# A change to a kernel

A Trainium2 kernel in raw Bass. Each change is traced through the code before it is run; then its result is given, and at the end why.

## The inputs

The reference program's inputs, by name, type and shape:

~~~text
x: float32 [4, 512, 512]
ctx_512: float32 [4, 512, 128]
L0_xattn_W_k: float32 [128, 128]
L0_xattn_b_k: float32 [128]
L0_xattn_ln_gamma: float32 [512]
L0_xattn_ln_beta: float32 [512]
L0_ffn_Wg: float32 [8, 512]
L0_ffn_W1: float32 [8, 352, 512]
L0_ffn_W2: float32 [8, 352, 512]
L0_ffn_W3: float32 [8, 512, 352]
~~~

## The kernel

This version passes the check below. Parts that the changes do not touch are left out, as marked.

~~~python
from contextlib import ExitStack
import numpy as np
import concourse.bass as bass
from concourse import mybir
ALU = mybir.AluOpType
ACT = mybir.ActivationFunctionType
F32, F16, BF16, I32, U32 = mybir.dt.float32, mybir.dt.float16, mybir.dt.bfloat16, mybir.dt.int32, mybir.dt.uint32
AX = mybir.AxisListType
P = 128
B, N, D = 4, 512, 512
C = 128
E, H = 8, 352
T = B * N
TPB = N // P
G = T // P
DC = D // P
HCH = [(0, 128), (128, 128), (256, 96)]
HC = len(HCH)
TOPK = 2
NT = (TOPK * T + E * (P - 1)) // P
NQ = NT + 1
ROW = D + E
XEPS, SEPS = 1e-5, 1e-6
NTHR = T // P
W12N, W3N = DC * 2 * H, HC * D
WH = W12N // 2
XAHEAD = 8
FIRST = -3
W3_ORDER = (4, 5, 6, 7, 0, 1, 2, 3)
PAIRS = E // 2
W3_LOAD_SLOT = (11, 12, 13, 14, 14, 15, 15, 16)
WARM_GATHER = 20
WARM_ROWS = 10
WARM_SLOT = 8
WARM_LATE = 8
WARM_LAST = 8
WARM_END = 10
WARM_TURN = 5
WARM_RANK = 3
WARM_START = 55
PART = (0, G - TPB, G)
GROUPS = ((0, 4), (4, 4), (8, 4), (12, 4))
NG = len(GROUPS)
TABLES = ((0, 0, 4), (1, 4, 4), (2, 8, 4), (3, 12, 2), (3, 14, 2))
COLS = TPB * TOPK
NUMBERED = 1
SPLIT = 13
ROOT = float(0x5F3759DF)
NSCALE = 2.0 ** 10
WSCALE = 2.0 ** 15
def wait(eng, sem, value):
    if isinstance(value, int) and value <= 0:
        return
    eng.wait_ge(sem, value)
def build(nc, x, xT, ctxT, wkT, bk, gamma, beta, wgT, w12, w3, out):
    ctx = ExitStack()
    with ctx:
        def sb(name, shape, dt=F32):
            return ctx.enter_context(nc.sbuf_tensor(name, shape, dt))
        def sem(name):
            return ctx.enter_context(nc.semaphore(name))
        bank = [ctx.enter_context(nc.psum_tensor(f"bank{i}", [P, 512], F32)) for i in range(8)]
        n_table = nc.dram_tensor("n_table", [T, ROW], F32, kind="Internal").ap()
        Wp = sb("Wp", [P, (E + 1) * 2 * W12N], F16)
        W3 = sb("W3", [P, E * W3N])
        wst = [Wp[:, (e + 1) * 2 * W12N:(e + 2) * 2 * W12N].bitcast(F32) for e in range(E)]
        stage = sb("stage", [P, DC * N + T])
        w3p = [stage[:, o:o + W3N].bitcast(F16) for o in (0, DC * N)]
        xT_s = stage[:, 0:DC * N]
        ctx_s = stage[:, DC * N:DC * N + T]
        wjunk = Wp[:, 0:WH].bitcast(BF16)
        x_s = [W3[:, g * D:(g + 1) * D] if g < G - TPB else stage[:, DC * N + (g - G + TPB) * D:DC * N + (g - G + TPB + 1) * D]
               for g in range(G)]
        wk_s = sb("wk_s", [P, C])
# ... lines 75 to 87 left out
        x1_s = sb("x1_s", [P, 2, D])
        n_s = sb("n_s", [P, 2, D])
        n_t = [n_s[:, 0, :], n_s[:, 1, :], x1_s[:, 0, :], x1_s[:, 1, :]]
        nT_s = sb("nT_s", [P, 2, D])
        junk = sb("junk", [P, D])
# ... lines 93 to 119 left out
        w3sh = sb("w3sh", [P, E])
        w3sc = sb("w3sc", [P, E])
        w3rec = sb("w3rec", [P, E])
        yinv = sb("yinv", [P, E])
# ... lines 124 to 173 left out
        tok16 = sb("tok16", [P, G, TOPK], F16)
        tfree = sb("tfree", [P, 2 * NQ])
        gidx = sb("gidx", [P, NQ], U32)
        sidx = sb("sidx", [P, NQ], U32)
        ecol = sb("ecol", [P, NQ])
        ecoli = sb("ecoli", [P, NQ], I32)
        half_kb = P * COLS // 2
        oh_r, oh_c = [[v.bitcast(F16).rearrange("p (r c) -> p r c", c=COLS) for v in homes] for homes in (
            (xT_s[:, 0:half_kb], xT_s[:, half_kb:2 * half_kb], kv_s[:, :], oT_s[:, :]),
            (xT_s[:, 2 * half_kb:3 * half_kb], xT_s[:, 3 * half_kb:4 * half_kb], kvg_s[:, :], kvj_s[:, :, :].rearrange("p a n -> p (a n)")))]
        cmp_t = beta_s[:, 0:NQ * E].rearrange("p (t e) -> p t e", e=E)
        zrow = prod_s
        w3junk = lwork[:, 0:W3N].bitcast(BF16)
        ng = [ng_s[:, k, :] for k in range(3)]
        nTm = [v[:, :].bitcast(F16) for v in (kvg_s, kv_s)]
        act_a = [L_s[:, k, 0:H] for k in range(2)]
        hid = [x1_s[:, k, 0:H] for k in range(2)]
        hT = [n_s[:, k, 0:HC * P].bitcast(F16).rearrange("p (k c m) -> p k (c m)", k=2, m=P) for k in range(2)]
        ym = [oT_s[:, :], kvj_s[:, :, :].rearrange("p a n -> p (a n)")]
        wm = sb("wm", [P, 2 * E])
        s_const = sem("s_const")
        s_key = sem("s_key")
        s_bk = sem("s_bk")
        s_gam = sem("s_gam")
        s_beta = sem("s_beta")
        s_cin = sem("s_cin")
        s_ctx1 = sem("s_ctx1")
        s_zst = sem("s_zst")
        s_xT = sem("s_xT")
        s_xl = [sem(f"s_xl{g}") for g in range(G)]
        s_w = [sem(f"s_wl{i}") for i in range(E)]
        s_w3 = [sem(f"s_w3_{i}") for i in range(E)]
        s_wq, s_wqp, s_wsum, s_wmax, s_wsh, s_wrs, s_wsc, s_wrec, s_winv = [
            sem(n) for n in ("s_wq", "s_wqp", "s_wsum", "s_wmax", "s_wsh", "s_wrs", "s_wsc", "s_wrec", "s_winv")]
        s_hi, s_lo = sem("s_hi"), sem("s_lo")
        s_w3q, s_w3qp, s_w3s, s_w3sh, s_w3r, s_w3sc, s_w3rec, s_yinv, s_yt = [
            sem(n) for n in ("s_w3q", "s_w3qp", "s_w3s", "s_w3sh", "s_w3r", "s_w3sc", "s_w3rec", "s_yinv", "s_yt")]
        s_w3h, s_w3l = sem("s_w3h"), sem("s_w3l")
        s_stn = [sem(f"s_stn{i}") for i in range(4)]
        s_wst = sem("s_wst")
        s_zr = sem("s_zr")
        s_ngam = sem("s_ngam")
        s_kvp, s_kv, s_kneg, s_kvc, s_kvjp, s_kvj = [sem(n) for n in ("s_kvp", "s_kv", "s_kneg", "s_kvc", "s_kvjp", "s_kvj")]
        s_Gp, s_G, s_op, s_o, s_ogp, s_prod, s_mp, s_msq, s_kvg = [
            sem(n) for n in ("s_Gp", "s_G", "s_op", "s_o", "s_ogp", "s_prod", "s_mp", "s_msq", "s_kvg")]
        s_dl, s_ed, s_wd, s_w1, s_w2, s_wi = [sem(n) for n in ("s_dl", "s_ed", "s_wd", "s_w1", "s_w2", "s_wi")]
        s_bn, s_mv, s_va, s_al, s_S, s_T, s_L, s_E, s_ei, s_x1 = [
            sem(n) for n in ("s_bn", "s_mv", "s_va", "s_al", "s_S", "s_T", "s_L", "s_E", "s_ei", "s_x1")]
        s_xn, s_sq, s_vd, s_vr, s_rs, s_n, s_nTp, s_nT, s_scp, s_top, s_ti = [
            sem(n) for n in ("s_xn", "s_sq", "s_vd", "s_vr", "s_rs", "s_n", "s_nTp", "s_nT", "s_scp", "s_top", "s_ti")]
# ... lines 224 to 228 left out
        s_ng = [sem(f"s_ng{i}") for i in range(3)]
        s_mTp, s_mT, s_ml, s_ap, s_a, s_bp, s_h, s_hTp, s_hT, s_hl, s_yp, s_y, s_wm = [
            sem(n) for n in ("s_mTp", "s_mT", "s_ml", "s_ap", "s_a", "s_bp", "s_h", "s_hTp", "s_hT", "s_hl", "s_yp", "s_y", "s_wm")]
        s_d1, s_d2, s_d3 = sem("s_d1"), sem("s_d2"), sem("s_d3")
        s_sct = sem("s_sct")
        NCONST = 21
        def hold(eng, site, *waits):
            for s, v in waits:
                wait(eng, s, v)
            if all(isinstance(v, int) for _, v in waits):
                return
            if eng is nc.vector or eng.engine == nc.vector.engine:
                eng.memset(spare_v[:, site:site + 1], 0.0)
            else:
                eng.tensor_tensor(spare_p[0:1, site:site + 1], half[0:1, :], half[0:1, :], ALU.add)
        def real(b):
            return 0 <= b < B
        def row(g):
            return 0 <= g < G
        def batch_at(s, i, ahead):
            b = (s - i) // TPB + ahead
            return b if (s - i) % TPB == 0 and real(b) else None
        def score_bank(g):
            return bank[2 + g % 3] if g >= SPLIT - 2 else bank[7]
        def turn_bank(g):
            return bank[7] if g >= SPLIT and g % 2 else bank[6]
        def ring_free(eng, q):
            eng.wait_ge(s_eoff, 3)
            eng.wait_ge(s_op, B)
            if q >= 2:
                eng.wait_ge(s_S, G)
        def ybank(t):
            return bank[7] if t % 2 else bank[4]
        block = ctx.enter_context(nc.Block())
        @block.sync
        def _(eng):
            xrows = x.rearrange("(g p) d -> g p d", p=P)
            orows = out[0:T, :].rearrange("(g p) d -> g p d", p=P)
            nrows = n_table.rearrange("(g p) d -> g p d", p=P)
            def load_x(g):
                eng.dma_start(x_s[g], xrows[g]).then_inc(s_xl[g], 16)
            def load_xT(b):
                eng.wait_ge(s_op, b)
                eng.dma_start(xT_s, xT[bass.ds(b, 1)].rearrange("a p n -> p (a n)")).then_inc(s_xT, 16)
            def load_w12(e):
                eng.dma_start(wst[e], w12[e]).then_inc(s_w[e], 16)
            for dst, src in ((ctx_s[:, 0:N], ctxT[:, 0:N]), (wk_s[:, :], wkT)):
                eng.dma_start(dst, src).then_inc(s_key, 16)
            eng.dma_start(bk_s[:, :], bk).then_inc(s_bk, 16)
            eng.dma_start(xT_s, xT[0]).then_inc(s_xT, 16)
# ... lines 279 to 291 left out
            def slot(s):
# ... lines 293 to 302 left out
                if row(s - 1):
                    g = s - 1
                    eng.wait_ge(s_x1, g + 1)
                    eng.dma_start(orows[bass.ds(g, 1)].rearrange("a p d -> (a p) d"), x_s[g]).then_inc(s_xl[g], 16)
                    eng.wait_ge(s_n, g + 1)
                    eng.dma_start(nrows[bass.ds(g, 1), :, 0:D].rearrange("a p d -> (a p) d"), n_t[g % 4]).then_inc(s_stn[g % 4], 16)
            def router_store(part):
                g0, g1 = PART[part], PART[part + 1]
                eng.wait_ge(s_d3, part + 1)
                eng.dma_start(nrows[bass.ds(g0, g1 - g0), :, D:ROW].rearrange("g p k -> p g k"),
                              wrow[:, bass.ds(g0, g1 - g0), :]).then_inc(s_wst, 16)
            for s in range(FIRST, G + 1):
                slot(s)
# ... lines 316 to 321 left out
        def _(eng):
# ... lines 323 to 336 left out
            for dst, step, n, first, mul in ((iota, 1, P, 0, 0), (thr, P, NTHR, 0, 0), (tok1, P, G, 1, 1), (dump1, 0, 1, T + 1, 1),
                                             (ecode, NTHR, E, 0, 0), (epart, 0, E, 0, 1)):
                eng.iota(dst[:, :], [[step, n]], base=first, channel_multiplier=mul,
                         allow_small_or_imprecise_dtypes=True).then_inc(s_const, 1)
            eng.memset(emask[:, :], 1.0).then_inc(s_const, 1)
            eng.memset(mone[:, :], -1.0).then_inc(s_const, 1)
# ... lines 343 to 346 left out
            eng.affine_select(out=emask[:, :], in_=emask[:, :], compare_op=ALU.is_ge, fill=0.0, base=NTHR - 1,
                              pattern=[[NTHR, E]], channel_multiplier=-1).then_inc(s_const, 1)
            def scale(g):
                k = g % 2
                eng.wait_ge(s_va, g + 1)
                wait(eng, s_T, g - 1)
                eng.tensor_tensor(alpha[:, k:k + 1], va[:, k:k + 1], half[:, :], ALU.pow).then_inc(s_al, 1)
            def norm(g):
                k = g % 2
                eng.wait_ge(s_sq, g + 1)
                eng.tensor_tensor(vd[:, k:k + 1], ssq[:, k:k + 1], inv_d[:, :], ALU.mult).then_inc(s_vd, 1)
                eng.wait_ge(s_vd, g + 1)
                eng.tensor_tensor(vr[:, k:k + 1], vd[:, k:k + 1], eps_x[:, :], ALU.add).then_inc(s_vr, 1)
                eng.wait_ge(s_vr, g + 1)
                wait(eng, s_n, g - 1)
                eng.tensor_tensor(rstd[:, k:k + 1], vr[:, k:k + 1], half[:, :], ALU.pow).then_inc(s_rs, 1)
                hold(eng, 0, (s_rs, g + 1), (s_stn[g % 4], 16 * (g // 4)), (s_nTp, g - 3))
                eng.tensor_scalar(n_t[g % 4], x_s[g], xneg[:, k:k + 1], rstd[:, k:k + 1], ALU.add, ALU.mult).then_inc(s_n, 1)
            def gamma_keys(b):
                eng.wait_ge(s_kvc, b + 1)
                wait(eng, s_ngam, 1)
                wait(eng, s_S, TPB * b)
                eng.tensor_tensor(kvg_s[:, :], kv_s[:, :], gam_s[:, :], ALU.mult).then_inc(s_kvg, 1)
            def router_gap(b):
                cols = bass.ds(b * TPB, TPB)
                eng.wait_ge(s_ti, TPB * (b + 1) + 1)
                pair = slice(b % 2 * TPB, (b % 2 + 1) * TPB)
                eng.tensor_tensor(dlt[:, cols], top[:, pair, 1], top[:, pair, 0], ALU.subtract).then_inc(s_dl, 1)
            def router_weights(part):
                g0, g1 = PART[part], PART[part + 1]
                cols = slice(g0, g1)
                eng.wait_ge(s_ed, part + 1)
                eng.tensor_tensor(wden[:, cols], edl[:, cols], ones[:, 0:g1 - g0], ALU.add).then_inc(s_wd, 1)
                eng.wait_ge(s_wd, part + 1)
                w1 = wpair[:, cols, 0:1].rearrange("p g a -> p (g a)")
                w2 = wpair[:, cols, 1:2].rearrange("p g a -> p (g a)")
                eng.tensor_tensor(w1, wden[:, cols], mone[:, 0:1].to_broadcast([P, g1 - g0]), ALU.pow).then_inc(s_w1, 1)
                eng.wait_ge(s_w1, part + 1)
                eng.tensor_tensor(w2, edl[:, cols], w1, ALU.mult).then_inc(s_w2, 1)
            def weights_by_class(part):
                g0, g1 = PART[part], PART[part + 1]
                shape = [P, g1 - g0, E]
                eng.wait_ge(s_oh, (NG - 1, NG)[part])
                eng.wait_ge(s_w1, part + 1)
                eng.tensor_tensor(wrow[:, g0:g1, :], oh[:, g0:g1, 0, :], wpair[:, g0:g1, 0:1].to_broadcast(shape), ALU.mult).then_inc(s_d1, 1)
                eng.wait_ge(s_w2, part + 1)
                eng.tensor_tensor(wsplit[:, g0:g1, :], oh[:, g0:g1, 1, :], wpair[:, g0:g1, 1:2].to_broadcast(shape), ALU.mult).then_inc(s_d2, 1)
                eng.wait_ge(s_d1, part + 1)
                eng.wait_ge(s_d2, part + 1)
                eng.tensor_tensor(wrow[:, g0:g1, :], wrow[:, g0:g1, :], wsplit[:, g0:g1, :], ALU.add).then_inc(s_d3, 1)
# ... lines 397 to 424 left out
            def gather(t):
                if t >= NT:
                    return
                wait(eng, s_mTp, t - 2)
                wait(eng, s_wm, t - 2)
                eng.indirect_dma_start(out=ng[t % 3], out_offset=None, in_=n_table,
                                       in_offset=bass.IndirectOffsetOnAxis(ap=gidx[:, t:t + 1], axis=0)).then_inc(s_ng[t % 3], 16)
            gather(0)
            gather(1)
# ... lines 434 to 437 left out
            def row_weights(t):
                eng.wait_ge(s_ng[t % 3], 16 * (t // 3 + 1))
                eng.wait_ge(s_yinv, 1)
                wait(eng, s_y, t - 1)
                eng.tensor_tensor(wm[:, t % 2 * E:(t % 2 + 1) * E], ng[t % 3][:, D:ROW], yinv[:, :], ALU.mult).then_inc(s_wm, 1)
            for t in range(NT):
# ... lines 444 to 446 left out
                wait(eng, s_sct, 16 * t)
                eng.indirect_dma_start(out=out, out_offset=bass.IndirectOffsetOnAxis(ap=sidx[:, t:t + 1], axis=0),
                                       in_=ym[t % 2], in_offset=None, compute_op=ALU.add).then_inc(s_sct, 16)
        @block.scalar
        def _(eng):
            eng.wait_ge(s_const, 5)
            eng.activation(spare_a[:, 0:1], half[:, :], ACT.Exp)
            def kv_evac(b):
                eng.wait_ge(s_kvp, b + 1)
                wait(eng, s_kvg, b)
                wait(eng, s_kneg, b)
                eng.activation(kv_s[:, :], bank[0][:, :], ACT.Identity, bias=bk_s[:, 0:1], accum_out=ksum[:, 0:1]).then_inc(s_kv, 1)
            def kvj_evac(b):
                eng.wait_ge(s_kvjp, b + 1)
                wait(eng, s_op, b)
                wait(eng, s_Gp, b)
                eng.activation(kvj_s[:, :, :].rearrange("p a n -> p (a n)"), bank[1][:, :], ACT.Copy).then_inc(s_kvj, 1)
            def o_evac(b):
                eng.wait_ge(s_op, b + 1)
                wait(eng, s_S, TPB * b)
                wait(eng, s_prod, b)
                eng.activation(oT_s[:, :], bank[1][:, :], ACT.Copy).then_inc(s_o, 1)
            def scaled(g):
                k = g % 2
                eng.wait_ge(s_S, g + 1)
                eng.wait_ge(s_al, g + 1)
                wait(eng, s_x1, g - 1)
                eng.activation(L_s[:, k, :], bank[2 + g % 3][:, :], ACT.Copy, scale=alpha[:, k:k + 1]).then_inc(s_T, 1)
            def turned(g):
                eng.wait_ge(s_nTp, g + 1)
                eng.wait_ge(s_scp, g + 1)
                eng.activation(nT_s[:, g % 2, :], turn_bank(g)[:, :], ACT.Copy).then_inc(s_nT, 1)
            def weigh(g):
                k = g % 2
                eng.wait_ge(s_L, g + 1)
                wait(eng, s_ei, g - 1)
                eng.activation(L_s[:, k, :], L_s[:, k, :], ACT.Exp, scale=-1.0, bias=lmin[:, k:k + 1],
                               accum_out=esum[:, k:k + 1]).then_inc(s_E, 1)
            def spread(g):
                k = g % 2
                eng.wait_ge(s_xn, g + 1)
                wait(eng, s_vd, g - 1)
                wait(eng, s_sq, g)
                eng.activation(junk[:, :], x_s[g], ACT.Square, bias=xneg[:, k:k + 1],
                               accum_out=ssq[:, k:k + 1]).then_inc(s_sq, 1)
# ... lines 492 to 496 left out
                    scaled(s + 1)
                if 0 <= s + 3 < 2 * E:
                    squares((s + 3) // 2, (s + 3) % 2)
                b = batch_at(s, 2, 2)
                if b is not None:
                    kv_evac(b)
                b = batch_at(s, 3, 2)
                if b is not None:
                    kvj_evac(b)
                if row(s - 1):
                    spread(s - 1)
                if row(s + 1):
                    weigh(s + 1)
                b = batch_at(s, 0, 1)
                if b is not None:
                    o_evac(b)
            def w3_square(k):
                e = W3_ORDER[2 * k]
                eng.wait_ge(s_w3[e], 16)
                eng.wait_ge(s_w3[e + 1], 16)
                wait(eng, s_w3q, k)
                eng.wait_ge(s_x1, G)
                eng.activation(w3junk[:, :], W3[:, e * W3N:(e + 2) * W3N], ACT.Square, accum_out=w3sq[:, e // 2:e // 2 + 1]).then_inc(s_w3q, 1)
            def number(q):
                eng.wait_ge(s_ohp, q + 1)
                for i in range(TPB):
                    cols = slice(i * TOPK, (i + 1) * TOPK)
                    eng.activation(oh_r[q][:, :, cols], oh_r[q][:, :, cols], ACT.Copy,
                                   scale=tok1[:, q * TPB + i:q * TPB + i + 1]).then_inc(s_ohn, 1)
            def router_exp(part):
                g0, g1 = PART[part], PART[part + 1]
                eng.wait_ge(s_dl, g1 // TPB)
                eng.activation(edl[:, g0:g1], dlt[:, g0:g1], ACT.Exp).then_inc(s_ed, 1)
            def squares(k, h):
                eng.wait_ge(s_w[k], 16)
                wait(eng, s_wq, 2 * k + h)
                eng.activation(wjunk, wst[k][:, h * WH:(h + 1) * WH], ACT.Square,
                               accum_out=wsq[:, k, h:h + 1]).then_inc(s_wq, 1)
            def w12_high(k, h):
                if k >= E:
                    return
                eng.wait_ge(s_wsc, 1)
                if k == 0:
                    eng.wait_ge(s_wq, 2 * E)
                wait(eng, s_lo, 2 * k - 1)
                eng.activation(Wp[:, 2 * k * W12N + h * WH:2 * k * W12N + (h + 1) * WH], wst[k][:, h * WH:(h + 1) * WH],
                               ACT.Copy, scale=wscale[:, k:k + 1]).then_inc(s_hi, 1)
            def weight_loads(n):
                for e in [e for e, at in zip(W3_ORDER, W3_LOAD_SLOT) if at == n]:
                    if e < TPB:
                        for g in range(e * W3N // D, (e + 1) * W3N // D):
                            eng.wait_ge(s_xl[g], 32)
                        eng.wait_ge(s_n, (e + 1) * W3N // D)
                    eng.dma_start(W3[:, e * W3N:(e + 1) * W3N], w3[e]).then_inc(s_w3[e], 16)
            eng.wait_ge(s_bk, 16)
            kv_evac(0)
            kvj_evac(0)
            o_evac(0)
            for s in range(FIRST, G + 1):
                slot(s)
            turned(G - 3)
            turned(G - 2)
            router_exp(0)
            turned(G - 1)
            number(0)
            w3_square(0)
            router_exp(1)
            w3_square(1)
            w12_high(0, 0)
            w12_high(0, 1)
            eng.activation(spare_a[:, 1:2], half[:, :], ACT.Silu)
            w3_square(2)
            w3_square(3)
            def mT_evac(t):
                if t < NT:
                    eng.wait_ge(s_mTp, t + 1)
                    wait(eng, s_bp, t - 1)
                    eng.activation(nTm[t % 2][:, 0:D], bank[5][:, :], ACT.Copy, scale=NSCALE).then_inc(s_mT, 1)
            def w3_high(t, e, c):
                if t < NT:
                    wait(eng, s_yp, t - 1)
                    eng.activation(w3p[t % 2][:, c * D:(c + 1) * D], W3[:, bass.ds(e * W3N + c * D, D)], ACT.Copy,
                                   scale=w3sc[:, bass.ds(e, 1)]).then_inc(s_w3h, 1)
            def tile(t):
                r, e = t % 2, None
                if t > 0:
                    before = eng.value_load(ecoli[0:1, t - 1:t], min_val=0, max_val=E - 1)
                if t < NT:
                    e = eng.value_load(ecoli[0:1, t:t + 1], min_val=0, max_val=E - 1)
                    eng.wait_ge(s_ap, t + 1)
                    wait(eng, s_h, t - 1)
                    eng.activation(act_a[r], bank[r][:, 0:H], ACT.Silu, scale=winv[:, bass.ds(e, 1)]).then_inc(s_a, 1)
                if t > 0:
                    eng.wait_ge(s_hTp, t)
                    wait(eng, s_yp, t - 2)
                    eng.activation(hT[1 - r][:, 0, :], bank[6][:, 0:HC * P], ACT.Copy).then_inc(s_hT, 1)
                if t == 0:
                    mT_evac(1)
                    eng.wait_ge(s_w3sc, 1)
                w3_high(t, e, 0)
                if t > 0:
                    w12_high(t + 1, 1)
                w3_high(t, e, 1)
                if t > 0:
                    mT_evac(t + 1)
                w3_high(t, e, 2)
                w12_high(t + 2, 0)
                if t > 0:
                    eng.wait_ge(s_yp, t)
                    eng.wait_ge(s_wm, t)
                    wait(eng, s_sct, 16 * (t - 2))
                    eng.activation(ym[1 - r], ybank(t - 1)[:, :], ACT.Copy, scale=wm[:, bass.ds(before + (1 - r) * E, 1)]).then_inc(s_y, 1)
            eng.wait_ge(s_et, 1)
            eng.wait_ge(s_tab, len(TABLES))
            eng.wait_ge(s_winv, 2)
            for g in range(G - TPB, G):
                eng.wait_ge(s_xl[g], 32)
            mT_evac(0)
            w12_high(1, 0)
            w12_high(1, 1)
            for t in range(NT + 1):
                tile(t)
        @block.vector
        def _(eng):
            def centre_keys(b):
                eng.wait_ge(s_kv, b + 1)
                eng.tensor_scalar(kneg[:, :], ksum[:, :], -1.0 / N, None, ALU.mult).then_inc(s_kneg, 1)
                eng.wait_ge(s_kneg, b + 1)
                eng.tensor_scalar(kv_s[:, :], kv_s[:, :], kneg[:, 0:1], None, ALU.add).then_inc(s_kvc, 1)
            def gram_copy(b):
                eng.wait_ge(s_Gp, b + 1)
                wait(eng, s_ogp, b)
                eng.tensor_scalar(G_s[:, :], bank[0][:, 0:C], 1.0 / N, None, ALU.mult).then_inc(s_G, 1)
            def square_in(b):
                eng.wait_ge(s_ogp, b + 1)
                eng.wait_ge(s_o, b + 1)
                wait(eng, s_mp, b)
                eng.tensor_tensor(prod_s[:, :], bank[0][:, :], oT_s[:, :], ALU.mult).then_inc(s_prod, 1)
            def mean_square(b):
                eng.wait_ge(s_mp, b + 1)
                eng.tensor_scalar(msq[:, :], bank[1][:, 0:TPB], N * SEPS * XEPS, None, ALU.add).then_inc(s_msq, 1)
            def x_stats(g):
                k = g % 2
                eng.wait_ge(s_xl[g], 16)
                eng.bn_stats(bn[:, k, :], x_s[g]).then_inc(s_bn, 1)
                hold(eng, 3, (s_bn, g + 1))
                eng.bn_aggr(mv[:, k, :], bn[:, k, :]).then_inc(s_mv, 1)
            def scale_in(g):
                b, i, k = g // TPB, g % TPB, g % 2
                eng.wait_ge(s_mv, g + 1)
                eng.wait_ge(s_msq, b + 1)
                wait(eng, s_al, g - 1)
                eng.tensor_scalar(va[:, k:k + 1], mv[:, k, 1:2], N * SEPS, msq[:, i:i + 1], ALU.mult, ALU.add).then_inc(s_va, 1)
            def classes(q):
                g0, m = GROUPS[q]
                i0 = g0 % TPB
                eng.wait_ge(s_ti, g0 + m + 1)
                eng.tensor_copy(ids[:, g0:g0 + m, :], topi[:, i0:i0 + m, 0:2]).then_inc(s_wi, 1)
                eng.wait_ge(s_wi, q + 1)
                eng.tensor_tensor(oh[:, g0:g0 + m, :, :], ids[:, g0:g0 + m, :, None].to_broadcast([P, m, TOPK, E]),
                                  iota[:, None, None, 0:E].to_broadcast([P, m, TOPK, E]), ALU.is_equal).then_inc(s_oh, 1)
            def class_sums(q):
                g0, m = GROUPS[q]
                eng.wait_ge(s_oh, q + 1)
                with nc.allow_low_precision(reason="whole numbers up to 8"):
                    eng.tensor_reduce(csum[:, q, :], oh[:, g0:g0 + m, :, :].rearrange("p g k e -> p e (g k)"), AX.X, ALU.add).then_inc(s_cs, 1)
# ... lines 663 to 680 left out
            def ring(j):
                q, g0, m = TABLES[j]
                i0 = g0 % TPB * TOPK
                return oh_r[q][:, :, i0:i0 + m * TOPK], oh_c[q][:, :, i0:i0 + m * TOPK], slice(g0 * TOPK, (g0 + m) * TOPK)
            def compare(j):
                by_row, by_tile, cols = ring(j)
                q, _, m = TABLES[j]
                shape = [P, P, m * TOPK]
                ring_free(eng, q)
                eng.wait_ge(s_rqf, 2 * q + 1)
                eng.tensor_tensor(by_row, steps8[:, :, 0:shape[2]], rf[:, None, cols].to_broadcast(shape), ALU.is_equal).then_inc(s_ohp, 1)
                eng.wait_ge(s_rqf, 2 * q + 2)
                eng.tensor_tensor(by_tile, steps8[:, :, 0:shape[2]], qf[:, None, cols].to_broadcast(shape), ALU.is_equal).then_inc(s_ohc, 1)
            def number(j):
                by_row, _, cols = ring(j)
                _, g0, m = TABLES[j]
                eng.wait_ge(s_ohp, j + 1)
                eng.tensor_tensor(by_row, by_row, tok16[:, g0:g0 + m, :].rearrange("p g k -> p (g k)")[:, None, :].to_broadcast(
                    [P, P, m * TOPK]), ALU.mult).then_inc(s_ohr, 1)
            def weight_sums():
                eng.wait_ge(s_wqp, 1)
                eng.tensor_reduce(wsum[:, :], bank[1][:, 0:2 * E].rearrange("p (e h) -> p e h", h=2), AX.X, ALU.add).then_inc(s_wsum, 1)
                eng.wait_ge(s_wsum, 1)
                eng.tensor_tensor(wsum[:, :], wsum[:, :], guard[:, :], ALU.max).then_inc(s_wmax, 1)
                eng.wait_ge(s_wmax, 1)
                eng.tensor_scalar(wsh[:, :].bitcast(I32), wsum[:, :].bitcast(I32), 1, None, ALU.arith_shift_right).then_inc(s_wsh, 1)
                eng.wait_ge(s_wsh, 1)
                eng.tensor_scalar(wrs[:, :].bitcast(I32), wsh[:, :].bitcast(I32), -1.0, ROOT, ALU.mult, ALU.add).then_inc(s_wrs, 1)
            def weight_scale():
                eng.wait_ge(s_wrs, 1)
                eng.tensor_scalar(wscale[:, :], wrs[:, :], WSCALE, None, ALU.mult).then_inc(s_wsc, 1)
                eng.tensor_scalar(winvh[:, :], wrs[:, :], 2.0 ** 7 / (WSCALE * NSCALE), None, ALU.mult).then_inc(s_winv, 1)
                eng.reciprocal(wrec[:, :], wrs[:, :]).then_inc(s_wrec, 1)
                eng.wait_ge(s_wrec, 1)
                eng.tensor_scalar(winv[:, :], wrec[:, :], 1.0 / (WSCALE * NSCALE), None, ALU.mult).then_inc(s_winv, 1)
            def w12_low(k, h):
                if k >= E:
                    return
                eng.wait_ge(s_hi, 2 * k + h + 1)
                wait(eng, s_lo, 2 * k)
                cols = slice(h * WH, (h + 1) * WH)
                high = Wp[:, 2 * k * W12N:(2 * k + 1) * W12N]
                low = Wp[:, (2 * k + 1) * W12N:(2 * k + 2) * W12N]
                eng.scalar_tensor_tensor(low[:, cols], wst[k][:, cols], wscale[:, k:k + 1], high[:, cols],
                                         ALU.mult, ALU.subtract).then_inc(s_lo, 1)
            def least(g):
                k = g % 2
                hold(eng, 4, (s_T, g + 1), (s_E, g - 1))
                eng.tensor_tensor_reduce(L_s[:, k, :], L_s[:, k, :], beta_s[:, :], 1.0, 3.0e38, ALU.add, ALU.min,
                                         lmin[:, k:k + 1]).then_inc(s_L, 1)
# ... lines 731 to 741 left out
            def chosen(g):
                b, i = g // TPB, g % TPB
                eng.wait_ge(s_scp, g + 3)
                wait(eng, s_dl, b - 1)
                eng.max(top[:, g % (2 * TPB), :], score_bank(g)[:, 0:E]).then_inc(s_top, 1)
                eng.wait_ge(s_top, g + 1)
                eng.max_index(topi[:, i, :], top[:, g % (2 * TPB), :], score_bank(g)[:, 0:E]).then_inc(s_ti, 1)
# ... lines 749 to 789 left out
            eng.tensor_copy(eoff[:, :, :], ecode[:, None, :].to_broadcast([P, TPB, E])).then_inc(s_eoff, 1)
            eng.tensor_tensor(espread[:, :], epart[:, :], ecode[:, :], ALU.subtract).then_inc(s_esp, 1)
            eng.wait_ge(s_esp, 1)
            eng.tensor_tensor_reduce(espread[:, :], espread[:, :], emask[:, :], 1.0, 0.0, ALU.mult, ALU.add, jcol[:, :]).then_inc(s_jcol, 1)
# ... lines 794 to 820 left out
            def then(ins):
                steps[0] += 1
                ins.then_inc(s_r, 1)
                eng.wait_ge(s_r, steps[0])
# ... lines 825 to 828 left out
            then(eng.tensor_tensor_scan(tend[:, :], ntile[:, :], zero8[:, :], 0.0, ALU.add, ALU.add))
            then(eng.tensor_tensor(start[:, :], tend[:, :], ntile[:, :], ALU.subtract))
            eng.wait_ge(s_jcol, 1)
            then(eng.tensor_tensor_reduce(espread[:, :], start[:, :], emask[:, :], 1.0, 0.0, ALU.mult, ALU.add, qstart[:, :]))
            eng.tensor_scalar(sel[:, :], iota[:, 0:NQ], jcol[:, 0:1], qstart[:, 0:1], ALU.subtract, ALU.is_equal).then_inc(s_sel, 1)
            eng.wait_ge(s_tab, len(TABLES))
            eng.tensor_copy(tabT[:, :], bank[5][:, 0:P]).then_inc(s_tabT, 1)
# ... lines 836 to 841 left out
            then(eng.tensor_reduce(ecol[:, :], cmp_t, AX.X, ALU.add))
            then(eng.tensor_scalar(ecol[:, :], ecol[:, :], float(E - 1), None, ALU.min))
            eng.tensor_copy(ecoli[:, :], ecol[:, :]).then_inc(s_et, 1)
            def w3_sums():
                eng.wait_ge(s_w3qp, 1)
                eng.tensor_tensor(w3sum[:, :].rearrange("p (k a) -> p k a", a=2), bank[4][:, 0:PAIRS, None].to_broadcast([P, PAIRS, 2]),
                                  guard[:, :].rearrange("p (k a) -> p k a", a=2), ALU.max).then_inc(s_w3s, 1)
            def w3_scale():
                eng.wait_ge(s_w3s, 1)
                eng.tensor_scalar(w3sh[:, :].bitcast(I32), w3sum[:, :].bitcast(I32), 1, None, ALU.arith_shift_right).then_inc(s_w3sh, 1)
                eng.wait_ge(s_w3sh, 1)
                eng.tensor_scalar(w3rs[:, :].bitcast(I32), w3sh[:, :].bitcast(I32), -1.0, ROOT, ALU.mult, ALU.add).then_inc(s_w3r, 1)
                eng.wait_ge(s_w3r, 1)
                eng.tensor_scalar(w3sc[:, :], w3rs[:, :], WSCALE, None, ALU.mult).then_inc(s_w3sc, 1)
            def y_scale():
                eng.reciprocal(w3rec[:, :], w3rs[:, :]).then_inc(s_w3rec, 1)
                eng.wait_ge(s_winv, 2)
                eng.scalar_tensor_tensor(yinv[:, :], winv[:, :], 2.0 ** 28, winv[:, :], ALU.mult, ALU.mult).then_inc(s_yt, 1)
                eng.wait_ge(s_yt, 1)
                eng.wait_ge(s_w3rec, 1)
                eng.tensor_tensor(yinv[:, :], yinv[:, :], w3rec[:, :], ALU.mult).then_inc(s_yinv, 1)
            def w3_low(t, e, c):
                r = t % 2
                eng.wait_ge(s_w3h, HC * t + c + 1)
                eng.scalar_tensor_tensor(w3p[r][:, W3N + c * D:W3N + (c + 1) * D], W3[:, bass.ds(e * W3N + c * D, D)],
                                         w3sc[:, bass.ds(e, 1)], w3p[r][:, c * D:(c + 1) * D], ALU.mult, ALU.subtract).then_inc(s_w3l, 1)
            def low_rows(t):
                if t < NT:
                    eng.wait_ge(s_mT, t + 1)
                    eng.scalar_tensor_tensor(nTm[t % 2][:, D:2 * D], bank[5][:, :], NSCALE, nTm[t % 2][:, 0:D], ALU.mult,
                                             ALU.subtract).then_inc(s_ml, 1)
            def tile(t):
                r = t % 2
                if t < NT:
                    e = eng.value_load(ecoli[0:1, t:t + 1], min_val=0, max_val=E - 1)
                if t > 0:
                    w12_low(t + 1, 0)
                    eng.wait_ge(s_hT, t)
                    eng.tensor_tensor(hT[1 - r][:, 1, :], bank[6][:, 0:HC * P], hT[1 - r][:, 0, :], ALU.subtract).then_inc(s_hl, 1)
                if t < NT:
                    if t == 0:
                        low_rows(1)
                    w3_low(t, e, 0)
                    eng.wait_ge(s_a, t + 1)
                    eng.wait_ge(s_bp, t + 1)
                    wait(eng, s_hTp, t - 1)
                    eng.scalar_tensor_tensor(hid[r], bank[2 + r][:, 0:H], winvh[:, bass.ds(e, 1)], act_a[r], ALU.mult, ALU.mult).then_inc(s_h, 1)
                    if t > 0:
                        low_rows(t + 1)
                        w12_low(t + 1, 1)
                    w3_low(t, e, 1)
                    w3_low(t, e, 2)
                    if t == 0:
                        y_scale()
            eng.wait_ge(s_et, 1)
            w12_low(0, 0)
            w12_low(0, 1)
            low_rows(0)
            w3_sums()
            w3_scale()
            w12_low(1, 0)
            w12_low(1, 1)
            for t in range(NT + 1):
                tile(t)
        @block.tensor
        def _(eng):
            tabled = []
            wide = steps8[:, :, :].rearrange("p a c -> p (a c)")[:, 0:3 * P]
            def warm(moving, times, home=5):
                for _ in range(times):
                    eng.matmul(bank[home][:, P:P + moving.shape[-1]], ones16[:, :], moving, start=home != 5 or not tabled, stop=True,
                               skip_group_check=True)
            def rank(q):
                g0, m = GROUPS[q]
                eng.wait_ge(s_eoff, 3)
                eng.wait_ge(s_oh, q + 1)
                wait(eng, s_cs, q)
                eng.wait_ge(s_prod, B)
                wait(eng, s_pick, q)
                eng.matmul(bank[0][:, 0:m * E], ones16[:, :], eoff[:, 0:m, :].rearrange("p a e -> p (a e)"), start=True, stop=False)
                for a in range(m):
                    for earlier in range(q):
                        eng.matmul(bank[0][:, a * E:(a + 1) * E], ones16[:, :], csum[:, earlier, :], start=False, stop=False,
                                   skip_group_check=True)
                    for k in range(TOPK):
                        if a > 0:
                            eng.matmul(bank[0][:, a * E:m * E], ones16[:, :], oh[:, g0:g0 + m - a, k, :], start=False, stop=False,
                                       skip_group_check=True)
                for k in range(TOPK):
                    mm = eng.matmul(bank[0][:, 0:m * E], below[:, :], oh[:, g0:g0 + m, k, :], start=False, stop=(k == TOPK - 1))
                mm.then_inc(s_rank, 1)
            def counts():
                eng.wait_ge(s_wsum, 1)
                eng.wait_ge(s_cs, NG)
                for q in range(NG):
                    mm = eng.matmul(bank[1][:, 0:E], ones16[:, :], csum[:, q, :], start=(q == 0), stop=(q == NG - 1))
                mm.then_inc(s_cntp, 1)
            def table(j):
                q, g0, m = TABLES[j]
                i0 = g0 % TPB * TOPK
                if j < NUMBERED:
                    eng.wait_ge(s_ohn, TPB * (j + 1))
                else:
                    eng.wait_ge(s_ohr, j - NUMBERED + 1)
                eng.wait_ge(s_ohc, j + 1)
                for c in range(i0, i0 + m * TOPK):
                    mm = eng.matmul(bank[5][:, 0:P], oh_c[q][:, :, c], oh_r[q][:, :, c], start=(j == 0 and c == 0),
                                    stop=(j == len(TABLES) - 1 and c == i0 + m * TOPK - 1), skip_group_check=True)
                tabled.append(j)
                mm.then_inc(s_tab, 1)
            def keys(b):
                wait(eng, s_prod, b)
                eng.matmul(bank[0][:, :], wk_s[:, :], ctx_s[:, bass.ds(b * N, N)], start=True, stop=True).then_inc(s_kvp, 1)
            def turn_keys(b):
                eng.wait_ge(s_kvc, b + 1)
                wait(eng, s_msq, b)
                for c in range(TPB):
                    mm = eng.transpose(bank[1][:, c * C:(c + 1) * C], kv_s[:, c * P:(c + 1) * P], ident[:, :])
                mm.then_inc(s_kvjp, 1)
            def gram(b):
                eng.wait_ge(s_kvj, b + 1)
                eng.wait_ge(s_kv, b + 1)
                for c in range(TPB):
                    mm = eng.matmul(bank[0][:, 0:C], kvj_s[:, c, :], kvj_s[:, c, :], start=(c == 0), stop=(c == TPB - 1))
                mm.then_inc(s_Gp, 1)
            def outs(b):
                eng.wait_ge(s_xT, 16 * (b + 1))
                eng.wait_ge(s_kvj, b + 1)
                for c in range(DC):
                    mm = eng.matmul(bank[1][:, :], kvj_s[:, c, :], xT_s[:, c * N:(c + 1) * N], start=(c == 0), stop=(c == DC - 1))
                mm.then_inc(s_op, 1)
            def gram_outs(b):
                eng.wait_ge(s_G, b + 1)
                eng.wait_ge(s_o, b + 1)
                eng.matmul(bank[0][:, :], G_s[:, :], oT_s[:, :], start=True, stop=True).then_inc(s_ogp, 1)
            def squares(b):
                eng.wait_ge(s_prod, b + 1)
                for i in range(TPB):
                    mm = eng.matmul(bank[1][:, i:i + 1], prod_s[:, i * P:(i + 1) * P], ones[:, 0:1], start=True, stop=True)
                mm.then_inc(s_mp, 1)
            def sims(g):
                b, i = g // TPB, g % TPB
                eng.wait_ge(s_o, b + 1)
                eng.wait_ge(s_kvg, b + 1)
                wait(eng, s_T, g - 2)
                eng.matmul(bank[2 + g % 3][:, :], oT_s[:, i * P:(i + 1) * P], kvg_s[:, :], start=True, stop=True).then_inc(s_S, 1)
            def turn_n(g):
                eng.wait_ge(s_n, g + 1)
                wait(eng, s_nT, g - 1 if g > SPLIT else g)
                if g == SPLIT:
                    eng.wait_ge(s_ti, g - 1)
                for c in range(DC):
                    mm = eng.transpose(turn_bank(g)[:, c * P:(c + 1) * P], n_t[g % 4][:, c * P:(c + 1) * P], ident[:, :])
                mm.then_inc(s_nTp, 1)
            def weight_norms():
                eng.wait_ge(s_msq, B)
                eng.wait_ge(s_wq, 2 * E)
                eng.matmul(bank[1][:, 0:2 * E], ones[:, :], wsq[:, :, :].rearrange("p e h -> p (e h)"), start=True, stop=True).then_inc(s_wqp, 1)
            def router(g):
                eng.wait_ge(s_nT, g + 1)
                if score_bank(g) is bank[7]:
                    eng.wait_ge(s_ti, g + 1)
                else:
                    eng.wait_ge(s_T, G)
                    if g > SPLIT:
                        eng.wait_ge(s_ti, g - 1)
                for c in range(DC):
                    mm = eng.matmul(score_bank(g)[:, 0:E], nT_s[:, g % 2, c * P:(c + 1) * P], wg_s[:, c, :], start=(c == 0), stop=(c == DC - 1))
                mm.then_inc(s_scp, 1)
            def slot(s):
                b = batch_at(s, 1, 1)
# ... lines 1013 to 1083 left out
            eng.wait_ge(s_tabT, 1)
            eng.matmul(bank[6][:, 0:NQ], tabT[:, :], sel[:, :], start=True, stop=True).then_inc(s_gp, 1)
            warm(oh[:, :, :, :].rearrange("p g k e -> p (g k e)"), WARM_GATHER, 7)
            def turn_rows(t):
                if t < NT:
                    eng.wait_ge(s_ng[t % 3], 16 * (t // 3 + 1))
                    wait(eng, s_ml, t)
                    for c in range(DC):
                        mm = eng.transpose(bank[5][:, c * P:(c + 1) * P], ng[t % 3][:, c * P:(c + 1) * P], ident[:, :])
                    mm.then_inc(s_mTp, 1)
            def up(e, which, r):
                for c in range(DC):
                    n_high, n_low = [nTm[r][:, k * D + c * P:k * D + (c + 1) * P] for k in range(2)]
                    w_high, w_low = [Wp[:, bass.ds(e * (2 * W12N) + (k * W12N + (which * DC + c) * H), H)] for k in range(2)]
                    for k, (n_, w_) in enumerate(((n_high, w_high), (n_high, w_low), (n_low, w_high))):
                        mm = eng.matmul(bank[2 * which + r][:, 0:H], n_, w_, start=(c == 0 and k == 0),
                                        stop=(c == DC - 1 and k == 2))
                return mm
            def tile(t):
                r = t % 2
                if t < NT:
                    e = eng.value_load(ecoli[0:1, t:t + 1], min_val=0, max_val=E - 1)
                    eng.wait_ge(s_ml, t + 1)
                    if t < E:
                        eng.wait_ge(s_lo, 2 * t + 1)
                    wait(eng, s_a, t - 1)
                    up(e, 0, r).then_inc(s_ap, 1)
                if t == 0:
                    turn_rows(1)
                if t > 0:
                    eng.wait_ge(s_h, t)
                    wait(eng, s_hl, t - 1)
                    for c, (h0, n) in enumerate(HCH):
                        mm = eng.transpose(bank[6][0:n, c * P:(c + 1) * P], hid[1 - r][:, h0:h0 + n], ident[:, :])
                    mm.then_inc(s_hTp, 1)
                if t < NT:
                    wait(eng, s_h, t - 1)
                    if t < E:
                        eng.wait_ge(s_lo, 2 * t + 2)
                    up(e, 1, r).then_inc(s_bp, 1)
                if t > 0:
                    turn_rows(t + 1)
                    eng.wait_ge(s_w3l, HC * t)
                    eng.wait_ge(s_hl, t)
                    wait(eng, s_y, t - 2)
                    for c, (h0, n) in enumerate(HCH):
                        h_high, h_low = [hT[1 - r][0:n, k, c * P:(c + 1) * P] for k in range(2)]
                        w_high, w_low = [w3p[1 - r][0:n, k * W3N + c * D:k * W3N + (c + 1) * D] for k in range(2)]
                        for k, (h_, w_) in enumerate(((h_high, w_high), (h_low, w_high), (h_high, w_low))):
                            mm = eng.matmul(ybank(t - 1)[:, :], h_, w_, start=(c == 0 and k == 0),
                                            stop=(c == HC - 1 and k == 2))
                    mm.then_inc(s_yp, 1)
            eng.wait_ge(s_idx, 2)
            turn_rows(0)
            warm(oh[:, :, :, :].rearrange("p g k e -> p (g k e)"), WARM_ROWS, 7)
            eng.wait_ge(s_w3q, PAIRS)
            eng.wait_ge(s_ti, G + 1)
            eng.matmul(bank[4][:, 0:PAIRS], ones[:, :], w3sq[:, :], start=True, stop=True).then_inc(s_w3qp, 1)
            eng.wait_ge(s_et, 1)
            for t in range(NT + 1):
                tile(t)
def kernel(x, ctx_512, L0_xattn_W_k, L0_xattn_b_k, L0_xattn_ln_gamma, L0_xattn_ln_beta, L0_ffn_Wg, L0_ffn_W1, L0_ffn_W2, L0_ffn_W3):
    import concourse.bacc as bacc
    from concourse.bass_utils import run_bass_kernel_spmd
    def chunks(a):
        return np.ascontiguousarray(a.reshape(-1, P, a.shape[-1]).transpose(1, 0, 2))
    x = np.asarray(x)
    w1, w2, w3 = np.asarray(L0_ffn_W1), np.asarray(L0_ffn_W2), np.asarray(L0_ffn_W3)
    w12 = np.stack([w1.transpose(0, 2, 1), w2.transpose(0, 2, 1)], axis=2)
    w3t = w3.transpose(0, 2, 1)
    arrays = {
        "x": np.ascontiguousarray(x.reshape(T, D)),
# ... lines 1156 to 1162 left out
        "w12": np.stack([chunks(w12[e].reshape(D, 2 * H)).reshape(P, DC, 2, H).transpose(0, 2, 1, 3).reshape(P, DC * 2 * H) for e in range(E)]),
        "w3": np.stack([chunks(np.concatenate([w3t[e], np.zeros((HC * P - H, D), w3t.dtype)])).reshape(P, W3N) for e in range(E)]),
    }
    nc = bacc.Bacc("TRN2", target_bir_lowering=False, num_devices=1, dynamic_dma_scratch_size=8192)
    aps = [nc.dram_tensor(f"in_{k}", v.shape, F32, kind="ExternalInput").ap() for k, v in arrays.items()]
    out = nc.dram_tensor("out_0", [T + P, D], F32, kind="ExternalOutput").ap()
    build(nc, *aps, out)
    r = run_bass_kernel_spmd(nc, [{f"in_{k}": v for k, v in arrays.items()}], core_ids=[0])
    return r.results[0]["out_0"][:T].reshape(B, N, D)
~~~

## The check

Each version is built for the chip and then run in the instruction-level simulator with its race detector on. The run must end, and the outputs must be finite and agree with the reference within bounds. A version can fail by a data race, a semaphore race, a deadlock, NaN or inf, wrong values, a read of memory that it has not written, or a refusal by the build. The simulator fills memory that was never written with NaN and refuses most reads of bytes that still belong to an earlier tile.

## Change 1, to the kernel above

~~~diff
--- before.py
+++ after.py
@@ -28,6 +28,7 @@
 FIRST = -3
 W3_ORDER = (4, 5, 6, 7, 0, 1, 2, 3)
 PAIRS = E // 2
+FLOAT = 6
 W3_LOAD_SLOT = (11, 12, 13, 14, 14, 15, 15, 16)
 WARM_GATHER = 20
 WARM_ROWS = 10
@@ -189,6 +190,7 @@
         act_a = [L_s[:, k, 0:H] for k in range(2)]
         hid = [x1_s[:, k, 0:H] for k in range(2)]
         hT = [n_s[:, k, 0:HC * P].bitcast(F16).rearrange("p (k c m) -> p k (c m)", k=2, m=P) for k in range(2)]
+        hF = [n_s[:, k, HC * P:(HC + 1) * P] for k in range(2)]
         ym = [oT_s[:, :], kvj_s[:, :, :].rearrange("p a n -> p (a n)")]
         wm = sb("wm", [P, 2 * E])
         s_const = sem("s_const")
@@ -202,7 +204,8 @@
         s_xT = sem("s_xT")
         s_xl = [sem(f"s_xl{g}") for g in range(G)]
         s_w = [sem(f"s_wl{i}") for i in range(E)]
-        s_w3 = [sem(f"s_w3_{i}") for i in range(E)]
+        s_w3 = [sem(f"s_w3_{i}") for i in range(PAIRS)]
+        s_hf = sem("s_hf")
         s_wq, s_wqp, s_wsum, s_wmax, s_wsh, s_wrs, s_wsc, s_wrec, s_winv = [
             sem(n) for n in ("s_wq", "s_wqp", "s_wsum", "s_wmax", "s_wsh", "s_wrs", "s_wsc", "s_wrec", "s_winv")]
         s_hi, s_lo = sem("s_hi"), sem("s_lo")
@@ -257,6 +260,10 @@
             eng.wait_ge(s_op, B)
             if q >= 2:
                 eng.wait_ge(s_S, G)
+        def split_chunks(t):
+            return HC - 1 if t < FLOAT else HC
+        def w3_count(t):
+            return sum(split_chunks(j) for j in range(t + 1))
         def ybank(t):
             return bank[7] if t % 2 else bank[4]
         block = ctx.enter_context(nc.Block())
@@ -512,8 +519,7 @@
                     o_evac(b)
             def w3_square(k):
                 e = W3_ORDER[2 * k]
-                eng.wait_ge(s_w3[e], 16)
-                eng.wait_ge(s_w3[e + 1], 16)
+                eng.wait_ge(s_w3[e // 2], 16 * 2)
                 wait(eng, s_w3q, k)
                 eng.wait_ge(s_x1, G)
                 eng.activation(w3junk[:, :], W3[:, e * W3N:(e + 2) * W3N], ACT.Square, accum_out=w3sq[:, e // 2:e // 2 + 1]).then_inc(s_w3q, 1)
@@ -547,7 +553,7 @@
                         for g in range(e * W3N // D, (e + 1) * W3N // D):
                             eng.wait_ge(s_xl[g], 32)
                         eng.wait_ge(s_n, (e + 1) * W3N // D)
-                    eng.dma_start(W3[:, e * W3N:(e + 1) * W3N], w3[e]).then_inc(s_w3[e], 16)
+                    eng.dma_start(W3[:, e * W3N:(e + 1) * W3N], w3[e]).then_inc(s_w3[e // 2], 16)
             eng.wait_ge(s_bk, 16)
             kv_evac(0)
             kvj_evac(0)
@@ -589,18 +595,25 @@
                 if t > 0:
                     eng.wait_ge(s_hTp, t)
                     wait(eng, s_yp, t - 2)
-                    eng.activation(hT[1 - r][:, 0, :], bank[6][:, 0:HC * P], ACT.Copy).then_inc(s_hT, 1)
+                    n = split_chunks(t - 1) * P
+                    eng.activation(hT[1 - r][:, 0, 0:n], bank[6][:, 0:n], ACT.Copy).then_inc(s_hT, 1)
+                    if t - 1 < FLOAT:
+                        eng.activation(hF[1 - r], bank[6][:, n:n + P], ACT.Copy, scale=w3sc[:, bass.ds(before, 1)]).then_inc(s_hf, 1)
                 if t == 0:
                     mT_evac(1)
+                    w12_high(2, 0)
                     eng.wait_ge(s_w3sc, 1)
                 w3_high(t, e, 0)
                 if t > 0:
                     w12_high(t + 1, 1)
+                if 0 < t < FLOAT:
+                    mT_evac(t + 1)
                 w3_high(t, e, 1)
+                if t >= FLOAT:
+                    mT_evac(t + 1)
+                    w3_high(t, e, 2)
                 if t > 0:
-                    mT_evac(t + 1)
-                w3_high(t, e, 2)
-                w12_high(t + 2, 0)
+                    w12_high(t + 2, 0)
                 if t > 0:
                     eng.wait_ge(s_yp, t)
                     eng.wait_ge(s_wm, t)
@@ -862,7 +875,7 @@
                 eng.tensor_tensor(yinv[:, :], yinv[:, :], w3rec[:, :], ALU.mult).then_inc(s_yinv, 1)
             def w3_low(t, e, c):
                 r = t % 2
-                eng.wait_ge(s_w3h, HC * t + c + 1)
+                eng.wait_ge(s_w3h, w3_count(t - 1) + c + 1)
                 eng.scalar_tensor_tensor(w3p[r][:, W3N + c * D:W3N + (c + 1) * D], W3[:, bass.ds(e * W3N + c * D, D)],
                                          w3sc[:, bass.ds(e, 1)], w3p[r][:, c * D:(c + 1) * D], ALU.mult, ALU.subtract).then_inc(s_w3l, 1)
             def low_rows(t):
@@ -877,11 +890,15 @@
                 if t > 0:
                     w12_low(t + 1, 0)
                     eng.wait_ge(s_hT, t)
-                    eng.tensor_tensor(hT[1 - r][:, 1, :], bank[6][:, 0:HC * P], hT[1 - r][:, 0, :], ALU.subtract).then_inc(s_hl, 1)
+                    n = split_chunks(t - 1) * P
+                    eng.tensor_tensor(hT[1 - r][:, 1, 0:n], bank[6][:, 0:n], hT[1 - r][:, 0, 0:n], ALU.subtract).then_inc(s_hl, 1)
                 if t < NT:
                     if t == 0:
                         low_rows(1)
-                    w3_low(t, e, 0)
+                        w3_sums()
+                        w3_scale()
+                    else:
+                        w3_low(t, e, 0)
                     eng.wait_ge(s_a, t + 1)
                     eng.wait_ge(s_bp, t + 1)
                     wait(eng, s_hTp, t - 1)
@@ -889,16 +906,17 @@
                     if t > 0:
                         low_rows(t + 1)
                         w12_low(t + 1, 1)
+                    else:
+                        w3_low(t, e, 0)
                     w3_low(t, e, 1)
-                    w3_low(t, e, 2)
+                    if t >= FLOAT:
+                        w3_low(t, e, 2)
                     if t == 0:
                         y_scale()
             eng.wait_ge(s_et, 1)
             w12_low(0, 0)
             w12_low(0, 1)
             low_rows(0)
-            w3_sums()
-            w3_scale()
             w12_low(1, 0)
             w12_low(1, 1)
             for t in range(NT + 1):
@@ -1113,6 +1131,7 @@
                 if t > 0:
                     eng.wait_ge(s_h, t)
                     wait(eng, s_hl, t - 1)
+                    wait(eng, s_hf, min(t - 1, FLOAT))
                     for c, (h0, n) in enumerate(HCH):
                         mm = eng.transpose(bank[6][0:n, c * P:(c + 1) * P], hid[1 - r][:, h0:h0 + n], ident[:, :])
                     mm.then_inc(s_hTp, 1)
@@ -1123,15 +1142,22 @@
                     up(e, 1, r).then_inc(s_bp, 1)
                 if t > 0:
                     turn_rows(t + 1)
-                    eng.wait_ge(s_w3l, HC * t)
+                    eng.wait_ge(s_w3l, w3_count(t - 1))
                     eng.wait_ge(s_hl, t)
                     wait(eng, s_y, t - 2)
-                    for c, (h0, n) in enumerate(HCH):
+                    split = split_chunks(t - 1)
+                    for c, (h0, n) in enumerate(HCH[:split]):
                         h_high, h_low = [hT[1 - r][0:n, k, c * P:(c + 1) * P] for k in range(2)]
                         w_high, w_low = [w3p[1 - r][0:n, k * W3N + c * D:k * W3N + (c + 1) * D] for k in range(2)]
                         for k, (h_, w_) in enumerate(((h_high, w_high), (h_low, w_high), (h_high, w_low))):
                             mm = eng.matmul(ybank(t - 1)[:, :], h_, w_, start=(c == 0 and k == 0),
                                             stop=(c == HC - 1 and k == 2))
+                    if split < HC:
+                        eng.wait_ge(s_hf, t)
+                        n = HCH[split][1]
+                        before = eng.value_load(ecoli[0:1, t - 1:t], min_val=0, max_val=E - 1)
+                        mm = eng.matmul(ybank(t - 1)[:, :], hF[1 - r][0:n, :], W3[0:n, bass.ds(before * W3N + split * D, D)],
+                                        start=False, stop=True)
                     mm.then_inc(s_yp, 1)
             eng.wait_ge(s_idx, 2)
             turn_rows(0)
~~~

### Trace

1. Hunks in order:
 - `FLOAT = 6`.
 - `hF[k] = n_s[:, k, 384:512]`, F32.
 - `s_w3` shrinks from 8 to 4 semaphores, and `s_hf` is added.
 - `split_chunks` and `w3_count` are added.
 - `w3_square` waits for 32 on the pair's semaphore, and the W3 loads increment it.
 - Scalar `tile`: hT is cut to 2 chunks for early tiles, hF is written with scale `w3sc`, `w12_high(2, 0)` moves up in tile 0, `mT_evac` moves, and `w3_high(t, e, 2)` runs only for t >= 6.
 - Vector: `w3_low` counts change, hl is cut, `w3_sums`/`w3_scale` move into tile 0, and `w3_low(0, e, 0)` moves after hid.
 - Tensor: a wait on `s_hf`, new `s_w3l` counts, and an F32 matmul for the last chunk.

2. Can the merged `s_w3` be met early? Order 4,5,6,7,0,1,2,3 gives pairs 2,2,3,3,0,0,1,1. Each semaphore receives 16 + 16 and the only printed wait is for 32, the full sum. The Trainium skill warns about waiting for a partial sum when DMAs share a semaphore. No partial value is awaited here, so this closes.

3. Does hF overlap hT? hT takes F32 columns 0:384 of `n_s` (768 F16 values), and hF takes 384:512. The two are disjoint. The old tenant is `n_t[0]` or `n_t[1]`, stored by DMA and transposed by `turn_n`. hT already overwrites the same two tiles at the same point, so hF meets the same stores and transposes. The first hF write is in scalar tile 1, behind `s_hTp`, which follows the whole gather chain. The gather's own waits on the stores are left out; the verdict does not rest on them.

4. hF reuse: scalar tile t writes `hF[1 - r]`, last read by the y matmul of tile index t-3. `wait(eng, s_yp, t - 2)` stands before both activations and covers that index. For t=3, `s_yp >= 1` means y of tile 0 is finished. Closed.

5. Counts of w3. Highs and lows are 2 per tile for t=0..5, then 3.
 - `w3_count(-1)=0`, so tile 0 waits for 1 and 2.
 - Tile 1 waits for 3 and 4.
 - Tile 6 starts at `w3_count(5)=12` and waits for 13, 14, 15.
 - PE at t=1 needs `s_w3l >= 2`, at t=7 it needs 15, and at t=39=NT it needs 12+33*3=111, the total produced.
 - Vector tile 0 calls chunk 0 once in the `else` and chunk 1 once.
 All agree.

6. Is every `mT_evac` and `w12_high` issued once? `mT_evac(1)` is in tile 0, `mT_evac(t+1)` in the first branch for t=1..5, and in the second from t=6. `w12_high(2,0)` is now in tile 0, and the tail call requires t > 0, giving (3,0) at t=1. The sequence (0,0),(0,1),(1,0),(1,1),(2,0),(2,1),(3,0) is unchanged, so the `s_hi` numbers still match.

7. Could `w12_high(2, 0)` overwrite live data earlier? It writes over the first quarter of `wst[1]`. Its wait is `s_lo >= 3`, which is `w12_low(1, 0)`, the last reader of that half. `w12_low(1, 1)` reads the other half and the high area of expert 1. Closed.

8. Deadlock in tile 0:
 - Scalar does silu, `mT_evac(1)` (PE `turn_rows(1)`, needing `s_ml >= 1`), then the high with `s_lo >= 3`.
 - Vector gives lows 1..4 before its tile 0. These need only `s_hi` 4, issued before scalar tile 0.
 - Scalar then waits for `s_w3sc`.
 - Vector `low_rows(1)` needs `s_mT >= 2`, already produced, then runs the sums and scale.
 - hid needs `s_a` and `s_bp` 1. `s_bp` needs `s_lo >= 2`, already given.
 No cycle.

9. A middle trip, t=3: scalar `mT_evac(4)` now precedes `w3_high(3, e, 1)`. It needs `s_mTp >= 5` from PE tile 3, after `up(e, 1, r)`. PE needs `s_h >= 3`, `s_hl >= 2`, `s_hf >= 2`, `s_lo >= 8`; these come from earlier tiles of the other engines. `turn_rows(4)` stands before the `s_w3l` wait. No cycle. At t=7 and later PE asks `s_hf >= 6`, and hF runs for t=1..6, giving 6.

10. Moved `w3_sums` reads `bank[4]` late. The next writer is y of tile 0, in PE tile 1, behind `s_w3l >= 2`. Those lows follow `s_w3h`, which follows `s_w3sc`, which follows the sums. `up` uses banks 0 to 3. `y_scale` still follows the wait on `s_w3r`.

11. Last matmul legality: `hF[0:96]` by `W3[0:96, 512 columns]`, both F32 in SBUF, output one 2 KiB bank. The first fp16 matmul starts the group. No split matmul has c=2, so the only stop is the new one. `W3` is loaded before `s_w3q` reaches PAIRS, which PE awaited, and no later write to it is printed. Scale: the fp16 path uses h times (W3*w3sc), the new one (h*w3sc) times W3. These are equal. `w3sc` is ready because scalar awaited `s_w3sc` in tile 0. `before` is loaded at t > 0 on scalar, and anew on PE after `s_et`.

12. Rows 96..127 of `bank[6]` columns 256:384 are read by the hF activation. The old hT activation read the same rows, filled by the full-height `turn_n` transposes, and the matmul uses only 96 rows of hF.

13. Bank 6 in time: scalar issues hT with `s_hT`, then hF reading columns 256:384. Vector, released by `s_hT >= t`, reads columns 0:256 of the same bank. Nothing orders hF against hl. PE's next transposes wait for both `s_hl` and `s_hf`, so no write meets either read. The Trainium skill (PSUM) says that on the chip two engines reading one bank and quadrant together do collide. This is a real hazard on silicon. In the check, both accesses are reads of disjoint columns, and a data race normally needs a write. Whether its bank rule counts read pairs is not shown, so this stays open as the single risk.

14. Forecast: counts, reuse, deadlock, scaling and group flags all close. The riskiest new access is the hF read of `bank[6]`: its overwrite is closed by `wait(eng, s_hf, min(t - 1, FLOAT))`, while its overlap with vector's read is unordered. If the detector counts read pairs, the failure is B. The likelier result is a pass.

Verdict before the run: it passes the check (chance of passing: 66 in 100).

### Result

The version failed with a data race.

~~~text
PsumBankConflict: PSUM bank conflict (core 0): DVE READ(bank6) and the earlier Activation READ(bank6) both use PSUM bank 6, partitions 0-31, and nothing orders them: the earlier instruction is Activation instruction #125 and engine DVE is only synchronized with Activation instructions through #124.
Prior Instruction I-1468 : ACT Activation out=[dt.float32@n_s_set+384:[[1024, 128], [1, 128]]] in=[dt.float32@bank6_set+256:[[512, 128], [1, 128]], 0, dt.float32@w3sc_set:R[Activation_tmp_1466][[8, 128], [1, 1]], 0] func=ActivationFunctionType.Copy  update:S[s_hf]++1
Current Instruction I-4638 : DVE TensorTensor wait:S[s_hT]>=1 out=[dt.float16@n_s_set+384:[[2048, 128], [1, 256]]] in=[dt.float32@bank6_set:[[512, 128], [1, 256]], dt.float16@n_s_set:[[2048, 128], [1, 256]]] op=AluOpType.subtract  update:S[s_hl]++1
~~~

## Trying a fix

Step 13 found this. The earlier READ(bank6), Activation #125, is the hF copy from column 256, updating `s_hf`. The DVE subtract waits only for `s_hT` at 1, covering Activation through #124. The rule counts read pairs, so the subtract must also wait for hF.

~~~diff
--- before.py
+++ after.py
@@ -892,4 +892,5 @@
                     eng.wait_ge(s_hT, t)
                     n = split_chunks(t - 1) * P
+                    eng.wait_ge(s_hf, min(t, FLOAT))
                     eng.tensor_tensor(hT[1 - r][:, 1, 0:n], bank[6][:, 0:n], hT[1 - r][:, 0, 0:n], ALU.subtract).then_inc(s_hl, 1)
                 if t < NT:
~~~

The new wait puts both scalar reads of `bank[6]` before the vector read in tiles 1 to 6; later tiles ask for 6, the total of `s_hf`. The hF copy directly follows hT on scalar and needs nothing later from vector, so no cycle arises. PE already waits for both readers. The remaining risk is a hidden fault in the moved work, the F32 matmul or left-out lines, none of which the first run reached fully. Chance of passing: 88 in 100.

The patched version passed the check.

The pass confirms that ordering the subtract behind hF cures the conflict and that the added wait causes no deadlock in the simulator; the patched version was not run on a chip. It gives up the overlap of hF with vector's subtract in tiles 1 to 6 and keeps the whole change. Scalar could instead issue hF before hT, so that `s_hT` follows both reads. The moved work passed only together, with no hunk tested alone.

## Why change 1 failed

The rule comes from the check's message and the Trainium skill's PSUM page: two engines on one bank and 32-partition quadrant must be ordered, reads and disjoint columns included. Before the change one activation read `0:HC * P`, and its own completion released vector.

That page measures ScalarE-read with VectorE-read raising `PSUM_COLLISION` and mostly returning wrong data. A run on a chip could go wrong too, wherever the two reads overlap in time.

The trace in hindsight. Step 13 went wrong at its close. It found the pair and cited the chip hazard, then set it aside with "a data race normally needs a write" and called the bank rule for read pairs "not shown".

The pair recurs in each of the six tiles t = 1..6, so the fault did not depend on a rare path.

Step 14 then took a pass as likelier, although an unordered pair had been found. The recounts in steps 5 and 9 hold: 2 per early tile, 15 after tile 6, 111 in all, and 6 for `s_hf`. The patched version passed with those counts unchanged, and no second fault appeared.

To carry over. When one PSUM read is split into two instructions on an engine, check that the semaphores another engine awaits before it touches that bank cover the last of them. Treat two reads from different engines in one bank and quadrant as a conflict when nothing orders them, even at disjoint columns.
